# Per-sample adapter projection, expert-gated LoRA layer and residual add

A Trainium2 kernel in raw Bass, and a series of changes to it. Each change is traced through the code, then its result is given.

For each of eight batch elements, the tensor engine computes y in eight 128-row chunks from the selected adapter weight (`stage1_chunk`). It then multiplies y by the joined LoRA-A, router and base matrices (`stage2`) and adds the gated LoRA-B product. Scalar makes the rounded `float32r` high part of each operand and vector the remainder, so each product is taken as three `float32r` partial products; chunks 0 and 1 of element 0 use plain float32. Vector also does the routing softmax apart from its exponential, which scalar takes, the top-8 selection and the residual sum, while the sync queue loads through slot rings such as `w_raw` and `c_raw` and stores from `res`. Ordering between and within engines is by counted semaphores, for example `w_hi_done`, `w_lo_done`, `c_lo_done` and `y_ps_done`.

## The reference

~~~python
import numpy as np
import jax
import jax.numpy as jnp
def _softmax(x, axis=-1):
    return jax.nn.softmax(x, axis=axis)
def _gelu(x):
    return jax.nn.gelu(x, approximate=True)
def _silu(x):
    return jax.nn.silu(x)
def _sigmoid(x):
    return jax.nn.sigmoid(x)
def _layernorm(x, axis=-1, eps=1e-05):
    m = jnp.mean(x, axis=axis, keepdims=True)
    v = jnp.var(x, axis=axis, keepdims=True)
    return (x - m) / jnp.sqrt(v + eps)
def _scatter_add(tgt, idx, src, axis=0):
    return tgt.at[idx].add(src)
def _segment_sum(src, seg, n):
    return jax.ops.segment_sum(src, seg, n)
kernel_name = 'mk_adaln_ffn_d1_seqx_r4_7b7b92'
def setup_inputs(seed: int=0):
    np.random.seed(seed)
    _w = jnp.asarray
    def _rec_inputs():
        import jax
        import jax.numpy as jnp
        _rk = jax.random.key(seed)
        x = -0.000125 + 0.9999 * jax.random.normal(jax.random.fold_in(_rk, 1), (8, 256, 1024), jnp.float32)
        _lenS = 256 - jax.random.randint(jax.random.fold_in(_rk, 7), (8,), 0, max(1, 256 // 4) + 1, jnp.int32)
        _lenS2 = 256 - jax.random.randint(jax.random.fold_in(_rk, 8), (8,), 0, max(1, 256 // 4) + 1, jnp.int32)
        itok_B_3_7 = jax.random.randint(jax.random.fold_in(_rk, 11), (8,), 3, 8, jnp.int32)
        return (x, itok_B_3_7)
    x, itok_B_3_7 = _rec_inputs()
    def _L0_cond_setup():
        import jax, jax.numpy as jnp
        import numpy as np
        MAX_LORAS, OUT, IN = (8, 1024, 1024)
        B, S = (4, 512)
        key = jax.random.key(seed)
        k1, k2, k3 = jax.random.split(key, 3)
        x = jax.random.normal(k1, (B, S, IN), dtype=jnp.float32)
        weight = jax.random.normal(k2, (MAX_LORAS, OUT, IN), dtype=jnp.float32) * 0.02
        adapter_ids = jax.random.randint(k3, (B,), 0, MAX_LORAS, dtype=jnp.int32)
        return {'x': x, 'weight': weight, 'adapter_ids': adapter_ids}
    _L0_cond_all = _L0_cond_setup()
    _L0_cond_in = {k: v for k, v in _L0_cond_all.items() if k in ('weight',)}
    del _L0_cond_all
    def _L0_ffn_setup():
        import jax, jax.numpy as jnp
        import numpy as np
        SCALING = 32.0 / 16.0
        key = jax.random.key(seed)
        ks = jax.random.split(key, 7)
        B, T, D, O, R, E = (4, 512, 1024, 1024, 16, 8)
        x = jax.random.normal(ks[0], (B, T, D), dtype=jnp.float32)
        base_W = jax.random.normal(ks[1], (O, D), dtype=jnp.float32) * D ** (-0.5)
        base_b = jax.random.normal(ks[2], (O,), dtype=jnp.float32) * 0.01
        router_W = jax.random.normal(ks[3], (2 * E - 1, D), dtype=jnp.float32) * D ** (-0.5)
        router_b = jax.random.normal(ks[4], (2 * E - 1,), dtype=jnp.float32) * 0.01
        A = jax.random.normal(ks[5], (E, R, D), dtype=jnp.float32) * D ** (-0.5)
        Bm = jax.random.normal(ks[6], (E, O, R), dtype=jnp.float32) * R ** (-0.5)
        assigned_idx = 0
        others = [i for i in range(E) if i != assigned_idx]
        expert_map = jnp.array([assigned_idx] * E + others, dtype=jnp.int32)
        return {'x': x, 'base_W': base_W, 'base_b': base_b, 'router_W': router_W, 'router_b': router_b, 'A': A, 'B': Bm, 'expert_map': expert_map}
    _L0_ffn_all = _L0_ffn_setup()
    _L0_ffn_in = {k: v for k, v in _L0_ffn_all.items() if k in ('base_W', 'base_b', 'router_W', 'router_b', 'A', 'B', 'expert_map')}
    del _L0_ffn_all
    return {'x': x, 'itok_B_3_7': itok_B_3_7, 'L0_cond_weight': _L0_cond_in['weight'], 'L0_ffn_base_W': _L0_ffn_in['base_W'], 'L0_ffn_base_b': _L0_ffn_in['base_b'], 'L0_ffn_router_W': _L0_ffn_in['router_W'], 'L0_ffn_router_b': _L0_ffn_in['router_b'], 'L0_ffn_A': _L0_ffn_in['A'], 'L0_ffn_B': _L0_ffn_in['B'], 'L0_ffn_expert_map': _L0_ffn_in['expert_map']}
def reference(x, itok_B_3_7, L0_cond_weight, L0_ffn_base_W, L0_ffn_base_b, L0_ffn_router_W, L0_ffn_router_b, L0_ffn_A, L0_ffn_B, L0_ffn_expert_map):
    import jax
    import jax.numpy as jnp
    def _L0_cond_ref(x, weight, adapter_ids):
        import jax, jax.numpy as jnp
        import numpy as np
        MAX_LORAS, OUT, IN = (8, 1024, 1024)
        B, S = (4, 512)
        w = weight[adapter_ids]
        return jnp.einsum('bsi,boi->bso', x, w)
    def _L0_ffn_ref(x, base_W, base_b, router_W, router_b, A, B, expert_map):
        import jax, jax.numpy as jnp
        import numpy as np
        SCALING = 32.0 / 16.0
        E = A.shape[0]
        base_out = jnp.einsum('btd,od->bto', x, base_W) + base_b
        logits = jnp.einsum('btd,nd->btn', x, router_W) + router_b
        probs = jax.nn.softmax(logits, axis=-1)
        topk_p, topk_i = jax.lax.top_k(probs, E)
        mapped = expert_map[topk_i]
        onehot = (mapped[..., None] == jnp.arange(E)).astype(x.dtype)
        w = jnp.einsum('btk,btke->bte', topk_p, onehot)
        h = jnp.einsum('btd,erd->bter', x, A)
        lora = jnp.einsum('bter,eor->bto', h * w[..., None], B) * SCALING
        return base_out + lora
    x = x + _L0_ffn_ref(_L0_cond_ref(x, L0_cond_weight, itok_B_3_7), L0_ffn_base_W, L0_ffn_base_b, L0_ffn_router_W, L0_ffn_router_b, L0_ffn_A, L0_ffn_B, L0_ffn_expert_map)
    return x
_drawn_inputs = setup_inputs
def setup_inputs(seed=0):
    import zlib
    import numpy as np
    out = dict(_drawn_inputs(seed))
    spreads = {}
    factors = {'L0_ffn_base_b': 7.376, 'L0_ffn_router_b': 4.883}
    for name, (base, spread) in spreads.items():
        noise = np.random.default_rng([zlib.crc32(name.encode()), seed]).standard_normal(out[name].shape)
        drawn = base * np.exp(spread * noise) if base else spread * noise
        out[name] = jnp.asarray(drawn.astype(out[name].dtype))
    for name, factor in factors.items():
        out[name] = (out[name] * factor).astype(out[name].dtype)
    return out
~~~

## The kernel

This version passes the check below.

~~~python
from contextlib import ExitStack
import concourse.bass as bass
from concourse import mybir
F32 = mybir.dt.float32
F32R = mybir.dt.float32r
I32 = mybir.dt.int32
ALU = mybir.AluOpType
ACT = mybir.ActivationFunctionType
AX = mybir.AxisListType
P = 128
W_SLOTS = 4
F32_CHUNKS = 2
C_SLOTS = 4
LORA_SCALE = 32.0 / 16.0
WARM_UP = 10
MARK = 3.0e38
def adaln_ffn_kernel(nc, xT, x, ids, wT, a_t, base_t, b_t, router_t, base_b, router_b, expert_map, out):
    NB, _, KC, T = xT.shape
    OC = wT.shape[1]
    D = KC * P
    NT = T // P
    ER = b_t.shape[0]
    NR = expert_map.shape[0]
    E = (NR + 1) // 2
    R = ER // E
    AR = ER + NR + 1
    NG = 3
    GROUP = (AR + D) // NG // 8 * 8 + 8
    EDGE = [0, AR + D - 2 * GROUP, AR + D - GROUP, AR + D]
    HWT = EDGE[1]
    assert EDGE[1] + P <= 512 and GROUP <= 512 and EDGE[1] > AR
    OUT = [0] + [e - AR for e in EDGE[1:]]
    CHUNK = KC * P
    PARTS = [(g, range(j, j + n)) for g, n in ((0, KC // 2), (1, 2), (2, 2)) for j in range(0, KC, n)]
    N_SHARED = 2 + len(PARTS)
    TOTAL = NB * OC
    PIECES = 4
    KP = KC // PIECES
    with ExitStack() as ctx:
        def sb(name, shape, dt=F32):
            return ctx.enter_context(nc.sbuf_tensor(name, shape, dt))
        def sem(name):
            return ctx.enter_context(nc.semaphore(name))
        w_raw = sb("w_raw", [P, W_SLOTS, KC, P])
        w_hi = sb("w_hi", [P, W_SLOTS, KC, P], F32R)
        w_lo = sb("w_lo", [P, W_SLOTS, KC, P], F32R)
        x_raw = sb("x_raw", [P, KC, T])
        x_split = sb("x_split", [P, KC, 2, T], F32R)
        y_part = sb("y_part", [P, 2, T])
        y_sum = sb("y_sum", [P, 2, T])
        y_hi = sb("y_hi", [P, KC, T], F32R)
        y_lo = sb("y_lo", [P, KC, T], F32R)
        c_raw = sb("c_raw", [P, C_SLOTS, CHUNK])
        router_raw = sb("router_raw", [P, KC, NR])
        s2_hi = sb("s2_hi", [P, KC, AR + D], F32R)
        s2_lo = sb("s2_lo", [P, KC, AR + D], F32R)
        b_hi = sb("b_hi", [P, D], F32R)
        b_lo = sb("b_lo", [P, D], F32R)
        bias = sb("bias", [P, D])
        router_bias = sb("router_bias", [P, NR])
        map_i = sb("map_i", [P, NR], I32)
        map_f = sb("map_f", [P, NR])
        expert_mask = sb("expert_mask", [P, E, NR])
        ident = sb("ident", [P, P])
        ids_sb = sb("ids_sb", [1, NB], I32)
        res = sb("res", [P, NT, D])
        logits = sb("logits", [P, NT, NR])
        shift = sb("shift", [P, NT, NR])
        row_max = sb("row_max", [P, NT])
        prob = sb("prob", [P, NT, NR])
        row_sum = sb("row_sum", [P, NT])
        inv_sum = sb("inv_sum", [P, NT])
        top8 = sb("top8", [P, NT, 8])
        marked = sb("marked", [P, NT, NR])
        picked = sb("picked", [P, NT, NR])
        by_expert = sb("by_expert", [P, NT, E, NR])
        gate = sb("gate", [P, NT, E])
        gate_n = sb("gate_n", [P, NT, E])
        hw = sb("hw", [P, NT, ER])
        hwt_hi = sb("hwt_hi", [P, NT, P], F32R)
        hwt_lo = sb("hwt_lo", [P, NT, P], F32R)
        y_ps = ctx.enter_context(nc.psum_tensor("y_ps", [P, 2, 512], F32))
        s2_ps = ctx.enter_context(nc.psum_tensor("s2_ps", [P, NG, NT, 512], F32))
        ids_in = sem("ids_in")
        x0_in = [sem(f"x0_in{j}") for j in range(PIECES)]
        w0_in = [sem(f"w0_in{j}") for j in range(PIECES)]
        x_in = sem("x_in")
        w_in = [sem(f"w_in{s}") for s in range(W_SLOTS)]
        c_in = [sem(f"c_in{s}") for s in range(C_SLOTS)]
        router_in = sem("router_in")
        small_in = sem("small_in")
        res_in = [sem(f"res_in{t}") for t in range(NT)]
        stored = [sem(f"stored{t}") for t in range(NT)]
        x0_hi_done = sem("x0_hi_done")
        x0_lo_done = sem("x0_lo_done")
        x_hi_done = sem("x_hi_done")
        x_lo_done = sem("x_lo_done")
        w_hi_done = sem("w_hi_done")
        w_lo_done = sem("w_lo_done")
        c_hi_done = sem("c_hi_done")
        c_lo_done = sem("c_lo_done")
        router_hi_done = sem("router_hi_done")
        router_lo_done = sem("router_lo_done")
        pad_done = sem("pad_done")
        ident_done = sem("ident_done")
        y_ps_done = sem("y_ps_done")
        y_part_done = sem("y_part_done")
        y_sum_done = sem("y_sum_done")
        y_hi_done = sem("y_hi_done")
        y_lo_done = sem("y_lo_done")
        y_free = sem("y_free")
        ar_done = sem("ar_done")
        shifted = sem("shifted")
        exp_done = sem("exp_done")
        hw_done = sem("hw_done")
        hwt_done = sem("hwt_done")
        hwt_hi_done = sem("hwt_hi_done")
        hwt_lo_done = sem("hwt_lo_done")
        s2_ps_done = sem("s2_ps_done")
        out_done = sem("out_done")
        res_biased = sem("res_biased")
        chain_done = sem("chain_done")
        gate_done = sem("gate_done")
        mask_done = sem("mask_done")
        block = ctx.enter_context(nc.Block())
        SHARED_AT = {o: o - 2 for o in range(2, OC)}
        def w_uses(m, slot):
            return m if slot == 0 else m + 1
        def split(b, o):
            return OC * b + o - F32_CHUNKS + 1
        def shared(c):
            raw = c_raw[:, c % C_SLOTS, :]
            if c == 0:
                return a_t, raw.rearrange("p (k e) -> p k e", k=KC), s2_hi[:, :, 0:ER], s2_lo[:, :, 0:ER]
            if c == N_SHARED - 1:
                return b_t, raw, b_hi[:, :], b_lo[:, :]
            g, ks = PARTS[c - 1]
            n = OUT[g + 1] - OUT[g]
            k = slice(ks.start, ks.stop)
            cols = slice(AR + OUT[g], AR + OUT[g + 1])
            return (base_t[:, k, OUT[g]:OUT[g + 1]], raw[:, 0:len(ks) * n].rearrange("p (k n) -> p k n", n=n),
                    s2_hi[:, k, cols], s2_lo[:, k, cols])
        @block.sync
        def _(sp):
            sp.dma_start(ids_sb[:, :], ids).then_inc(ids_in, 16)
            def adapter(b):
                return sp.value_load(ids_sb[0:1, bass.ds(b, 1)], min_val=0, max_val=wT.shape[0] - 1)
            def load_x0(j):
                k = slice(j * KP, (j + 1) * KP)
                sp.dma_start(x_raw[:, k, :], xT[0, :, k, :]).then_inc(x0_in[j], 16)
            def load_w(a, o, slot):
                sp.dma_start(w_raw[:, slot, :, :], wT[bass.ds(a, 1), o].rearrange("a p k o -> (a p) k o")).then_inc(w_in[slot], 16)
            def load_shared(c):
                if c >= C_SLOTS:
                    sp.wait_ge(c_lo_done, c - C_SLOTS + 1)
                src, raw, _, _ = shared(c)
                sp.dma_start(raw, src).then_inc(c_in[c % C_SLOTS], 16)
            def load_res(b, t, first=False):
                if not first:
                    sp.wait_ge(stored[t], 16 * b)
                sp.dma_start(res[:, t, :], x[b, t * P:(t + 1) * P, :] if first else
                             x[bass.ds(b, 1), t * P:(t + 1) * P, :].rearrange("b p d -> (b p) d")).then_inc(res_in[t], 16)
            def store(b, t, group_runs):
                for g0, g1 in group_runs:
                    sp.wait_ge(out_done, NG * (NT * b + t) + g1)
                    cols = slice(OUT[g0], OUT[g1])
                    dst = out[b, t * P:(t + 1) * P, cols] if isinstance(b, int) else \
                        out[bass.ds(b, 1), t * P:(t + 1) * P, cols].rearrange("b p d -> (b p) d")
                    sp.dma_start(dst, res[:, t, cols]).then_inc(stored[t], 16)
            def element(b, last=False):
                if not last:
                    sp.wait_ge(x_lo_done, 2 * b)
                    sp.dma_start(x_raw[:, :, :], xT[bass.ds(b + 1, 1)].rearrange("b p k t -> (b p) k t")).then_inc(x_in, 16)
                this = adapter(b)
                nxt = None if last else adapter(b + 1)
                for o in range(OC):
                    if o == 0 or not last:
                        sp.wait_ge(w_lo_done, split(b, 3 + o))
                        load_w(this if o == 0 else nxt, (OC - 1 + o) % OC, (OC - 1 + o) % W_SLOTS)
                    if o in (2, 3):
                        load_res(b, o - 2)
                for t in range(NT):
                    store(b, t, [(0, 2), (2, 3)] if last and t == NT - 1 else [(0, NG)])
            load_x0(0)
            load_x0(1)
            sp.wait_ge(ids_in, 16)
            id0 = adapter(0)
            for j in range(PIECES):
                k = slice(j * KP, (j + 1) * KP)
                sp.dma_start(w_raw[:, 0, k, :], wT[bass.ds(id0, 1), 0, :, k, :].rearrange("a p k o -> (a p) k o")).then_inc(w0_in[j], 16)
                if j + 2 < PIECES:
                    load_x0(j + 2)
            for o in range(1, W_SLOTS):
                load_w(id0, o, o)
            for o in range(W_SLOTS, OC):
                if o - W_SLOTS < F32_CHUNKS:
                    sp.wait_ge(y_ps_done, o - W_SLOTS + 1)
                else:
                    sp.wait_ge(w_lo_done, split(0, o - W_SLOTS))
                load_w(id0, o, o % W_SLOTS)
                if o == W_SLOTS:
                    sp.dma_start(router_raw[:, :, :], router_t).then_inc(router_in, 16)
                load_shared(o - W_SLOTS)
            for src, dst in ((expert_map, map_i), (router_b, router_bias), (base_b, bias)):
                sp.dma_start(dst[:, :], src.rearrange("(a n) -> a n", a=1).to_broadcast([P, src.shape[0]])).then_inc(small_in, 16)
            for c in range(4, N_SHARED - 1):
                load_shared(c)
            load_shared(N_SHARED - 1)
            sp.wait_ge(x0_lo_done, PIECES)
            sp.wait_ge(y_ps_done, F32_CHUNKS)
            sp.dma_start(x_raw[:, :, :], xT[1]).then_inc(x_in, 16)
            id1 = adapter(1)
            for o in range(OC - 1):
                sp.wait_ge(w_lo_done, split(0, OC + o - W_SLOTS))
                load_w(id1, o, o % W_SLOTS)
                if o in (4, 5):
                    load_res(0, o - 4, first=True)
            for t in range(NT):
                store(0, t, [(0, NG)])
            with sp.Fori(1, NB - 1) as b:
                element(b)
            element(NB - 1, last=True)
            for t in range(NT):
                sp.wait_ge(stored[t], 16 * (NB + (t == NT - 1)))
        @block.scalar
        def _(act):
            def shared_hi(c):
                act.wait_ge(c_in[c % C_SLOTS], 16 * (c // C_SLOTS + 1))
                _, raw, hi, _ = shared(c)
                nc.scalar.copy(hi, raw).then_inc(c_hi_done, 1)
            def adapter_hi(b, o, reused=True):
                slot = o % W_SLOTS
                act.wait_ge(w_in[slot], 16 * w_uses((OC // W_SLOTS) * b + o // W_SLOTS, slot))
                if reused:
                    act.wait_ge(y_ps_done, OC * b + o - W_SLOTS + 1)
                nc.scalar.copy(w_hi[:, slot, :, :], w_raw[:, slot, :, :]).then_inc(w_hi_done, 1)
            def make_y_part(b, o, first=False):
                act.wait_ge(y_ps_done, OC * b + o + 1)
                if not first or o >= F32_CHUNKS + 2:
                    act.wait_ge(y_sum_done, OC * b + o - 1)
                nc.scalar.copy(y_part[:, o % 2, :], y_ps[:, o % 2, T:2 * T]).then_inc(y_part_done, 1)
            def make_y_hi(b, o, first=False):
                act.wait_ge(y_sum_done, OC * b + o + 1)
                if o == 0 and not first:
                    act.wait_ge(y_free, b)
                nc.scalar.copy(y_hi[:, o, :], y_sum[:, o % 2, :]).then_inc(y_hi_done, 1)
            def x_hi(b):
                act.wait_ge(x_in, 16 * (b + 1))
                for g in range(2):
                    k = slice(g * KC // 2, (g + 1) * KC // 2)
                    nc.scalar.copy(x_split[:, k, 0, :], x_raw[:, k, :]).then_inc(x_hi_done, 1)
            def exponential(b):
                act.wait_ge(shifted, b + 1)
                nc.scalar.activation(prob[:, :, :], shift[:, :, :], ACT.Exp).then_inc(exp_done, 1)
            def make_hwt_hi(b):
                act.wait_ge(hwt_done, b + 1)
                nc.scalar.copy(hwt_hi[:, :, :], s2_ps[:, 0, :, HWT:HWT + P]).then_inc(hwt_hi_done, 1)
            def element(b, last=False):
                for o in range(OC):
                    make_y_part(b, o)
                    more = not last or o + W_SLOTS < OC
                    if more and o < OC - 1:
                        adapter_hi(b, o + W_SLOTS)
                    make_y_hi(b, o)
                    if more and o == OC - 1:
                        adapter_hi(b, o + W_SLOTS)
                if not last:
                    x_hi(b)
                exponential(b)
                make_hwt_hi(b)
            for j in range(PIECES):
                k = slice(j * KP, (j + 1) * KP)
                act.wait_ge(x0_in[j], 16)
                nc.scalar.copy(x_split[:, k, 0, :], x_raw[:, k, :]).then_inc(x0_hi_done, 1)
            make_y_hi(0, 0, first=True)
            for o in range(F32_CHUNKS, W_SLOTS):
                adapter_hi(0, o, reused=False)
            for o in range(1, OC):
                if o >= F32_CHUNKS:
                    make_y_part(0, o, first=True)
                if o < F32_CHUNKS:
                    make_y_hi(0, o, first=True)
                if o + 3 < OC:
                    adapter_hi(0, o + 3, reused=o + 3 - W_SLOTS >= F32_CHUNKS)
                if o == 1:
                    act.wait_ge(router_in, 16)
                    nc.scalar.copy(s2_hi[:, :, ER:ER + NR], router_raw[:, :, :]).then_inc(router_hi_done, 1)
                if o >= F32_CHUNKS:
                    make_y_hi(0, o, first=True)
                if o in SHARED_AT:
                    shared_hi(SHARED_AT[o])
            for c in range(len(SHARED_AT), N_SHARED - 1):
                shared_hi(c)
            exponential(0)
            shared_hi(N_SHARED - 1)
            x_hi(0)
            make_hwt_hi(0)
            for o in range(OC, OC + W_SLOTS):
                adapter_hi(0, o)
            with act.Fori(1, NB - 1) as b:
                element(b)
            element(NB - 1, last=True)
        @block.vector
        def _(dve):
            def shared_lo(c):
                dve.wait_ge(c_hi_done, c + 1)
                _, raw, hi, lo = shared(c)
                nc.vector.tensor_tensor(lo, raw, hi, ALU.subtract).then_inc(c_lo_done, 1)
            def adapter_lo(b, o):
                slot = o % W_SLOTS
                dve.wait_ge(w_hi_done, split(b, o))
                nc.vector.tensor_tensor(w_lo[:, slot, :, :], w_raw[:, slot, :, :], w_hi[:, slot, :, :],
                                        ALU.subtract).then_inc(w_lo_done, 1)
            def x_lo(b, g):
                k = slice(g * KC // 2, (g + 1) * KC // 2)
                dve.wait_ge(x_hi_done, 2 * b + g + 1)
                nc.vector.tensor_tensor(x_split[:, k, 1, :], x_raw[:, k, :], x_split[:, k, 0, :],
                                        ALU.subtract).then_inc(x_lo_done, 1)
            def make_y_lo(b, o):
                dve.wait_ge(y_hi_done, OC * b + o + 1)
                nc.vector.tensor_tensor(y_lo[:, o, :], y_sum[:, o % 2, :], y_hi[:, o, :],
                                        ALU.subtract).then_inc(y_lo_done, 1)
            def per_tile(ap, n):
                return ap.rearrange("p (t n) -> p t n", t=1).to_broadcast([P, NT, n])
            def routing(b):
                at = 11 * b
                dve.wait_ge(ar_done, b + 1)
                nc.vector.tensor_tensor(logits[:, :, :], s2_ps[:, 0, :, ER:ER + NR], per_tile(router_bias[:, :], NR),
                                        ALU.add).then_inc(chain_done, 1)
                dve.wait_ge(chain_done, at + 1)
                nc.vector.tensor_reduce(row_max[:, :], logits[:, :, :], AX.X, ALU.max).then_inc(chain_done, 1)
                for t in range(NT):
                    nc.vector.max(top8[:, t, :], logits[:, t, :]).then_inc(chain_done, 1)
                dve.wait_ge(chain_done, at + 4)
                nc.vector.tensor_tensor(shift[:, :, :], logits[:, :, :],
                                        row_max[:, :].rearrange("p (t n) -> p t n", n=1).to_broadcast([P, NT, NR]),
                                        ALU.subtract).then_inc(shifted, 1)
                for t in range(NT):
                    nc.vector.match_replace(marked[:, t, :], top8[:, t, :], logits[:, t, :], MARK).then_inc(chain_done, 1)
                dve.wait_ge(exp_done, b + 1)
                nc.vector.tensor_reduce(row_sum[:, :], prob[:, :, :], AX.X, ALU.add).then_inc(chain_done, 1)
                dve.wait_ge(chain_done, at + 6)
                for t in range(NT):
                    nc.vector.scalar_tensor_tensor(out=picked[:, t, :], in0=marked[:, t, :], scalar=row_max[:, t:t + 1],
                                                   in1=prob[:, t, :], op0=ALU.is_gt, op1=ALU.mult).then_inc(chain_done, 1)
                dve.wait_ge(chain_done, at + 9)
                nc.vector.tensor_tensor(by_expert[:, :, :, :],
                                        picked[:, :, :].rearrange("p t (e n) -> p t e n", e=1).to_broadcast([P, NT, E, NR]),
                                        expert_mask[:, :, :].rearrange("p (t e) n -> p t e n", t=1).to_broadcast([P, NT, E, NR]),
                                        ALU.mult).then_inc(chain_done, 1)
                nc.vector.reciprocal(inv_sum[:, :], row_sum[:, :]).then_inc(chain_done, 1)
                dve.wait_ge(chain_done, at + 10)
                nc.vector.tensor_reduce(gate[:, :, :], by_expert[:, :, :, :], AX.X, ALU.add).then_inc(gate_done, 1)
                dve.wait_ge(gate_done, 2 * b + 1)
                nc.vector.scalar_tensor_tensor(out=gate_n[:, :, :], in0=gate[:, :, :], scalar=LORA_SCALE,
                                               in1=inv_sum[:, :].rearrange("p (t n) -> p t n", n=1).to_broadcast([P, NT, E]),
                                               op0=ALU.mult, op1=ALU.mult).then_inc(gate_done, 1)
                dve.wait_ge(gate_done, 2 * b + 2)
                nc.vector.tensor_tensor(hw[:, :, :].rearrange("p t (e r) -> p t e r", e=E),
                                        s2_ps[:, 0, :, 0:ER].rearrange("p t (e r) -> p t e r", e=E),
                                        gate_n[:, :, :].rearrange("p t (e r) -> p t e r", r=1).to_broadcast([P, NT, E, R]),
                                        ALU.mult).then_inc(hw_done, 1)
            def add_bias(b):
                for t in range(NT):
                    dve.wait_ge(res_in[t], 16 * (b + 1))
                    nc.vector.tensor_tensor(res[:, t, :], res[:, t, :], bias[:, :], ALU.add).then_inc(res_biased, 1)
            def make_hwt_lo(b):
                dve.wait_ge(hwt_hi_done, b + 1)
                nc.vector.tensor_tensor(hwt_lo[:, :, :], s2_ps[:, 0, :, HWT:HWT + P], hwt_hi[:, :, :],
                                        ALU.subtract).then_inc(hwt_lo_done, 1)
            def output(b):
                for t in range(NT):
                    dve.wait_ge(res_biased, NT * b + t + 1)
                    for g in range(NG):
                        dve.wait_ge(s2_ps_done, NG * (NT * b + t) + g + 1)
                        cols = slice(OUT[g], OUT[g + 1])
                        skip = AR if g == 0 else 0
                        nc.vector.tensor_tensor(res[:, t, cols], s2_ps[:, g, t, skip:skip + OUT[g + 1] - OUT[g]],
                                                res[:, t, cols], ALU.add).then_inc(out_done, 1)
            def make_y_sum(b, o):
                dve.wait_ge(y_part_done, split(b, o))
                nc.vector.tensor_tensor(y_sum[:, o % 2, :], y_ps[:, o % 2, 0:T], y_part[:, o % 2, :],
                                        ALU.add).then_inc(y_sum_done, 1)
            def element(b, last=False):
                for o in range(OC):
                    make_y_sum(b, o)
                    more = not last or o + W_SLOTS - 1 < OC
                    if more and o < OC - 1:
                        adapter_lo(b, o + W_SLOTS - 1)
                    make_y_lo(b, o)
                    if more and o == OC - 1:
                        adapter_lo(b, o + W_SLOTS - 1)
                if not last:
                    x_lo(b, 0)
                    x_lo(b, 1)
                routing(b)
                add_bias(b)
                make_hwt_lo(b)
                output(b)
            for j in range(PIECES):
                k = slice(j * KP, (j + 1) * KP)
                dve.wait_ge(x0_hi_done, j + 1)
                nc.vector.tensor_tensor(x_split[:, k, 1, :], x_raw[:, k, :], x_split[:, k, 0, :],
                                        ALU.subtract).then_inc(x0_lo_done, 1)
            steps = [("w2", ""), ("w3", ""), ("w4", ""), ("w5", "w6"), ("c0", "w7"), ("c1", "c2"), ("c3", ""), ("", "c4")]
            def split_lo(what):
                if what:
                    n = int(what[1:])
                    adapter_lo(0, n) if what[0] == "w" else shared_lo(n)
            for o, (before, after) in enumerate(steps):
                if o < F32_CHUNKS:
                    dve.wait_ge(y_ps_done, o + 1)
                    nc.vector.tensor_copy(y_sum[:, o, :], y_ps[:, o, 0:T]).then_inc(y_sum_done, 1)
                else:
                    make_y_sum(0, o)
                split_lo(before)
                make_y_lo(0, o)
                split_lo(after)
                if o == 2:
                    dve.wait_ge(router_hi_done, 1)
                    nc.vector.tensor_tensor(s2_lo[:, :, ER:ER + NR], router_raw[:, :, :], s2_hi[:, :, ER:ER + NR],
                                            ALU.subtract).then_inc(router_lo_done, 1)
            for c in range(5, N_SHARED - 1):
                shared_lo(c)
            dve.wait_ge(small_in, 48)
            nc.vector.tensor_copy(map_f[:, :], map_i[:, :]).then_inc(mask_done, 1)
            dve.wait_ge(mask_done, 1)
            for e in range(E):
                nc.vector.tensor_scalar(expert_mask[:, e, :], map_f[:, :], float(e), None, ALU.is_equal).then_inc(mask_done, 1)
            dve.wait_ge(mask_done, 1 + E)
            routing(0)
            shared_lo(N_SHARED - 1)
            x_lo(0, 0)
            make_hwt_lo(0)
            x_lo(0, 1)
            for o in range(OC, OC + W_SLOTS - 1):
                adapter_lo(0, o)
            add_bias(0)
            output(0)
            with dve.Fori(1, NB - 1) as b:
                element(b)
            element(NB - 1, last=True)
        @block.tensor
        def _(pe):
            def stage1_chunk(b, o):
                slot = o % W_SLOTS
                pe.wait_ge(w_lo_done, split(b, o))
                pe.wait_ge(y_sum_done, OC * b + o - 1)
                for k in range(KC):
                    nc.tensor.matmul(y_ps[:, o % 2, :], w_hi[:, slot, k, :],
                                     x_split[:, k, :, :].rearrange("p s t -> p (s t)"), start=(k == 0), stop=False)
                    mm = nc.tensor.matmul(y_ps[:, o % 2, 0:T], w_lo[:, slot, k, :], x_split[:, k, 0, :],
                                          start=False, stop=(k == KC - 1))
                mm.then_inc(y_ps_done, 1)
            def stage1_float32(o):
                if o > 0:
                    pe.wait_ge(w_in[o], 16)
                for k in range(KC):
                    if o == 0 and k % KP == 0:
                        pe.wait_ge(x0_in[k // KP], 16)
                        pe.wait_ge(w0_in[k // KP], 16)
                    mm = nc.tensor.matmul(y_ps[:, o, 0:T], w_raw[:, o, k, :], x_raw[:, k, :], start=(k == 0), stop=(k == KC - 1))
                mm.then_inc(y_ps_done, 1)
            def group(b, t, g, first=False, y_last=None):
                if not first:
                    pe.wait_ge(out_done, NG * (NT * (b - 1) + t) + g + 1)
                cols = slice(EDGE[g], EDGE[g + 1])
                dst = s2_ps[:, g, t, 0:EDGE[g + 1] - EDGE[g]]
                for k in range(KC):
                    if first and t == 0:
                        for c, (part, ks) in enumerate(PARTS):
                            if part == g and k == ks.start:
                                pe.wait_ge(c_lo_done, c + 2)
                    if y_last is not None and k == KC - 1:
                        pe.wait_ge(y_lo_done, y_last)
                    hi, lo = (y[:, k, t * P:(t + 1) * P] for y in (y_hi, y_lo))
                    nc.tensor.matmul(dst, hi, s2_hi[:, k, cols], start=(k == 0), stop=False)
                    nc.tensor.matmul(dst, hi, s2_lo[:, k, cols], start=False, stop=False)
                    mm = nc.tensor.matmul(dst, lo, s2_hi[:, k, cols], start=False, stop=(g == 0 and k == KC - 1))
                return mm
            def lora_b(t, g):
                dst = s2_ps[:, g, t, (AR if g == 0 else 0):EDGE[g + 1] - EDGE[g]]
                cols = slice(OUT[g], OUT[g + 1])
                skip = g == 0
                nc.tensor.matmul(dst, hwt_hi[:, t, :], b_hi[:, cols], start=False, stop=False, skip_group_check=skip)
                nc.tensor.matmul(dst, hwt_hi[:, t, :], b_lo[:, cols], start=False, stop=False, skip_group_check=skip)
                nc.tensor.matmul(dst, hwt_lo[:, t, :], b_hi[:, cols], start=False, stop=True,
                                 skip_group_check=skip).then_inc(s2_ps_done, 1)
            def stage2(b, first=False):
                if first:
                    pe.wait_ge(router_lo_done, 1)
                    pe.wait_ge(pad_done, 2)
                pe.wait_ge(y_lo_done, OC * (b + 1) - 1)
                group(b, 0, 0, first, y_last=OC * (b + 1))
                group(b, 1, 0, first).then_inc(ar_done, 1)
                group(b, 0, 1, first)
                group(b, 0, 2, first)
                pe.wait_ge(hw_done, b + 1)
                for t in range(NT):
                    mm = nc.tensor.matmul(s2_ps[:, 0, t, HWT:HWT + P], hw[:, t, :], ident[:, :], is_transpose=True,
                                          start=False, stop=True, skip_group_check=True)
                mm.then_inc(hwt_done, 1)
                group(b, 1, 1, first)
                if first:
                    pe.wait_ge(c_lo_done, N_SHARED)
                pe.wait_ge(hwt_lo_done, b + 1)
                for g in range(NG):
                    lora_b(0, g)
                for g in range(NG - 1):
                    lora_b(1, g)
                group(b, 1, 2, first).then_inc(y_free, 1)
                lora_b(1, 2)
            def element(b):
                pe.wait_ge(x_lo_done, 2 * b)
                for o in range(OC):
                    stage1_chunk(b, o)
                stage2(b)
            pe.wait_ge(ident_done, 2)
            for i in range(WARM_UP):
                nc.tensor.matmul(s2_ps[:, 2, 1, 0:P], ident[:, :], ident[:, :], start=True, stop=True)
            for o in range(F32_CHUNKS):
                stage1_float32(o)
            pe.wait_ge(x0_lo_done, PIECES)
            for o in range(F32_CHUNKS, OC):
                stage1_chunk(0, o)
            stage2(0, first=True)
            with pe.Fori(1, NB - 1) as b:
                element(b)
            element(NB - 1)
        @block.gpsimd
        def _(pool):
            nc.gpsimd.memset(ident[:, :], 0.0).then_inc(ident_done, 1)
            pool.wait_ge(ident_done, 1)
            nc.gpsimd.affine_select(out=ident[:, :], in_=ident[:, :], compare_op=ALU.not_equal, fill=1.0, base=0,
                                    pattern=[[-1, P]], channel_multiplier=1).then_inc(ident_done, 1)
            nc.gpsimd.memset(s2_hi[:, :, AR - 1:AR].bitcast(F32), 0.0).then_inc(pad_done, 1)
            nc.gpsimd.memset(s2_lo[:, :, AR - 1:AR].bitcast(F32), 0.0).then_inc(pad_done, 1)
def kernel(x, itok_B_3_7, L0_cond_weight, L0_ffn_base_W, L0_ffn_base_b, L0_ffn_router_W, L0_ffn_router_b,
           L0_ffn_A, L0_ffn_B, L0_ffn_expert_map):
    import numpy as np
    import concourse.bacc as bacc
    from concourse.bass_utils import run_bass_kernel_spmd
    nc = bacc.Bacc("TRN2", target_bir_lowering=False, num_devices=1)
    NB, T, D = x.shape
    NA = L0_cond_weight.shape[0]
    E, R, _ = L0_ffn_A.shape
    NR = L0_ffn_router_W.shape[0]
    KC = D // P
    x, cond, base, a, bm, router = (np.asarray(v) for v in (x, L0_cond_weight, L0_ffn_base_W, L0_ffn_A, L0_ffn_B, L0_ffn_router_W))
    arrays = {
        "xT": x.reshape(NB, T, KC, P).transpose(0, 3, 2, 1),
        "x": x,
        "ids": np.asarray(itok_B_3_7).reshape(1, NB),
        "wT": cond.reshape(NA, KC, P, KC, P).transpose(0, 1, 4, 3, 2),
        "a_t": a.reshape(E * R, KC, P).transpose(2, 1, 0),
        "base_t": base.reshape(D, KC, P).transpose(2, 1, 0),
        "b_t": bm.transpose(0, 2, 1).reshape(E * R, D),
        "router_t": router.reshape(NR, KC, P).transpose(2, 1, 0),
        "base_b": np.asarray(L0_ffn_base_b),
        "router_b": np.asarray(L0_ffn_router_b),
        "expert_map": np.asarray(L0_ffn_expert_map),
    }
    arrays = {name: np.ascontiguousarray(v) for name, v in arrays.items()}
    args = [nc.dram_tensor(f"in_{name}", v.shape, mybir.dt.from_np(v.dtype), kind="ExternalInput").ap() for name, v in arrays.items()]
    args.append(nc.dram_tensor("out", (NB, T, D), F32, kind="ExternalOutput").ap())
    adaln_ffn_kernel(nc, *args)
    result = run_bass_kernel_spmd(nc, [{f"in_{name}": v for name, v in arrays.items()}], core_ids=[0])
    return result.results[0]["out"]
~~~

## The check

Each version is built for the chip and then run in the instruction-level simulator with its race detector on. The run must end, and the outputs must be finite and agree with the reference within bounds. A version can fail by a data race (a PSUM bank conflict among them), a semaphore race, a deadlock, NaN or inf, wrong values, a read of memory that it has not written, or a refusal by the build. The simulator fills memory that was never written with NaN and refuses most reads of bytes that still belong to an earlier tile.

## Change 1, to the kernel above

~~~diff
--- before.py
+++ after.py
@@ -12,7 +12,7 @@
 F32_CHUNKS = 2
 C_SLOTS = 4
 LORA_SCALE = 32.0 / 16.0
-WARM_UP = 10
+WARM_UP = 8
 MARK = 3.0e38
 def adaln_ffn_kernel(nc, xT, x, ids, wT, a_t, base_t, b_t, router_t, base_b, router_b, expert_map, out):
     NB, _, KC, T = xT.shape
@@ -62,10 +62,10 @@
         map_f = sb("map_f", [P, NR])
         expert_mask = sb("expert_mask", [P, E, NR])
         ident = sb("ident", [P, P])
+        warm = sb("warm", [P, 512], mybir.dt.bfloat16)
         ids_sb = sb("ids_sb", [1, NB], I32)
         res = sb("res", [P, NT, D])
         logits = sb("logits", [P, NT, NR])
-        shift = sb("shift", [P, NT, NR])
         row_max = sb("row_max", [P, NT])
         prob = sb("prob", [P, NT, NR])
         row_sum = sb("row_sum", [P, NT])
@@ -192,23 +192,25 @@
                     load_x0(j + 2)
             for o in range(1, W_SLOTS):
                 load_w(id0, o, o)
+            sp.dma_start(router_raw[:, :, :], router_t).then_inc(router_in, 16)
+            load_shared(0)
             for o in range(W_SLOTS, OC):
                 if o - W_SLOTS < F32_CHUNKS:
                     sp.wait_ge(y_ps_done, o - W_SLOTS + 1)
                 else:
                     sp.wait_ge(w_lo_done, split(0, o - W_SLOTS))
                 load_w(id0, o, o % W_SLOTS)
-                if o == W_SLOTS:
-                    sp.dma_start(router_raw[:, :, :], router_t).then_inc(router_in, 16)
-                load_shared(o - W_SLOTS)
+                if o < W_SLOTS + 2:
+                    load_shared(o - W_SLOTS + 1)
             for src, dst in ((expert_map, map_i), (router_b, router_bias), (base_b, bias)):
                 sp.dma_start(dst[:, :], src.rearrange("(a n) -> a n", a=1).to_broadcast([P, src.shape[0]])).then_inc(small_in, 16)
-            for c in range(4, N_SHARED - 1):
+            for c in range(3, 8):
                 load_shared(c)
-            load_shared(N_SHARED - 1)
             sp.wait_ge(x0_lo_done, PIECES)
             sp.wait_ge(y_ps_done, F32_CHUNKS)
             sp.dma_start(x_raw[:, :, :], xT[1]).then_inc(x_in, 16)
+            for c in range(8, N_SHARED):
+                load_shared(c)
             id1 = adapter(1)
             for o in range(OC - 1):
                 sp.wait_ge(w_lo_done, split(0, OC + o - W_SLOTS))
@@ -272,30 +274,27 @@
                 k = slice(j * KP, (j + 1) * KP)
                 act.wait_ge(x0_in[j], 16)
                 nc.scalar.copy(x_split[:, k, 0, :], x_raw[:, k, :]).then_inc(x0_hi_done, 1)
-            make_y_hi(0, 0, first=True)
             for o in range(F32_CHUNKS, W_SLOTS):
                 adapter_hi(0, o, reused=False)
-            for o in range(1, OC):
+            act.wait_ge(router_in, 16)
+            nc.scalar.copy(s2_hi[:, :, ER:ER + NR], router_raw[:, :, :]).then_inc(router_hi_done, 1)
+            for o in range(OC):
                 if o >= F32_CHUNKS:
                     make_y_part(0, o, first=True)
-                if o < F32_CHUNKS:
-                    make_y_hi(0, o, first=True)
-                if o + 3 < OC:
-                    adapter_hi(0, o + 3, reused=o + 3 - W_SLOTS >= F32_CHUNKS)
-                if o == 1:
-                    act.wait_ge(router_in, 16)
-                    nc.scalar.copy(s2_hi[:, :, ER:ER + NR], router_raw[:, :, :]).then_inc(router_hi_done, 1)
-                if o >= F32_CHUNKS:
-                    make_y_hi(0, o, first=True)
+                if o + W_SLOTS < OC:
+                    adapter_hi(0, o + W_SLOTS, reused=o >= F32_CHUNKS)
+                make_y_hi(0, o, first=True)
                 if o in SHARED_AT:
                     shared_hi(SHARED_AT[o])
             for c in range(len(SHARED_AT), N_SHARED - 1):
                 shared_hi(c)
             exponential(0)
+            x_hi(0)
             shared_hi(N_SHARED - 1)
-            x_hi(0)
+            for o in range(OC, OC + W_SLOTS - 2):
+                adapter_hi(0, o)
             make_hwt_hi(0)
-            for o in range(OC, OC + W_SLOTS):
+            for o in range(OC + W_SLOTS - 2, OC + W_SLOTS):
                 adapter_hi(0, o)
             with act.Fori(1, NB - 1) as b:
                 element(b)
@@ -402,25 +401,24 @@
                 dve.wait_ge(x0_hi_done, j + 1)
                 nc.vector.tensor_tensor(x_split[:, k, 1, :], x_raw[:, k, :], x_split[:, k, 0, :],
                                         ALU.subtract).then_inc(x0_lo_done, 1)
-            steps = [("w2", ""), ("w3", ""), ("w4", ""), ("w5", "w6"), ("c0", "w7"), ("c1", "c2"), ("c3", ""), ("", "c4")]
-            def split_lo(what):
-                if what:
-                    n = int(what[1:])
-                    adapter_lo(0, n) if what[0] == "w" else shared_lo(n)
-            for o, (before, after) in enumerate(steps):
+            for o in range(F32_CHUNKS, W_SLOTS - 1):
+                adapter_lo(0, o)
+            for o in range(OC):
                 if o < F32_CHUNKS:
                     dve.wait_ge(y_ps_done, o + 1)
                     nc.vector.tensor_copy(y_sum[:, o, :], y_ps[:, o, 0:T]).then_inc(y_sum_done, 1)
                 else:
                     make_y_sum(0, o)
-                split_lo(before)
+                if o + W_SLOTS - 1 < OC:
+                    adapter_lo(0, o + W_SLOTS - 1)
                 make_y_lo(0, o)
-                split_lo(after)
+                if o in SHARED_AT:
+                    shared_lo(SHARED_AT[o])
                 if o == 2:
                     dve.wait_ge(router_hi_done, 1)
                     nc.vector.tensor_tensor(s2_lo[:, :, ER:ER + NR], router_raw[:, :, :], s2_hi[:, :, ER:ER + NR],
                                             ALU.subtract).then_inc(router_lo_done, 1)
-            for c in range(5, N_SHARED - 1):
+            for c in range(len(SHARED_AT), N_SHARED - 1):
                 shared_lo(c)
             dve.wait_ge(small_in, 48)
             nc.vector.tensor_copy(map_f[:, :], map_i[:, :]).then_inc(mask_done, 1)
@@ -429,12 +427,13 @@
                 nc.vector.tensor_scalar(expert_mask[:, e, :], map_f[:, :], float(e), None, ALU.is_equal).then_inc(mask_done, 1)
             dve.wait_ge(mask_done, 1 + E)
             routing(0)
+            x_lo(0, 0)
+            x_lo(0, 1)
             shared_lo(N_SHARED - 1)
-            x_lo(0, 0)
+            adapter_lo(0, OC)
+            adapter_lo(0, OC + 1)
             make_hwt_lo(0)
-            x_lo(0, 1)
-            for o in range(OC, OC + W_SLOTS - 1):
-                adapter_lo(0, o)
+            adapter_lo(0, OC + 2)
             add_bias(0)
             output(0)
             with dve.Fori(1, NB - 1) as b:
~~~

The change reorders the first element's loads and splits on the sync, scalar and vector queues, drops `steps`, and edits `WARM_UP` and the buffer list. Two things are to be checked: whether the waits in `load_shared` can all be met under the new orders of `shared_hi` and `shared_lo`, and whether every buffer that `routing` and `exponential` name, such as `shift` and `prob`, is allocated.

Vector splits chunks 0 to 5 in steps 2 to 7, then 6 to 10, then 11 after `routing(0)`; scalar keeps the same order. `load_shared(c)` waits for `c_lo_done` >= `c - 3`. Load 4 is thus released in step 2, load 8 by chunk 4 in step 6, and load 11 by chunk 7, so these waits can be met.

`prob` keeps its `sb` line. The line for `shift` is gone, while `routing` and `exponential` still name it. Those bodies run only after `nc.Block()`, behind every `sb` call, so allocation comes first.

The diff adds `warm`, 1024 bytes per partition. `w_raw` through `bias` take 198,112 bytes, and `router_bias` through `hwt_hi` take 14,124 with `warm` and without `shift`, together 212,236 before any padding. The Trainium skill's page "SBUF — State Buffer" gives 224 KiB less 16 KiB of descriptor scratch, about 212,992. At most 756 bytes remain when `hwt_lo` asks for 2 × 128 × 4 = 1024, so its allocation cannot be made and the build stops there, before the missing `shift`.

Verdict: the build refuses it.

Result: the version was refused by the build.

~~~text
AssertionError: ran out of SBUF while allocating tensor hwt_lo (dt.float32r[128, 2, 128]); need 1024B, have 480B (base=228864, top=229344)
  line 565, in kernel: adaln_ffn_kernel(nc, *args)
  line 81, in adaln_ffn_kernel: hwt_lo = sb("hwt_lo", [P, NT, P], F32R)
  line 41, in sb: return ctx.enter_context(nc.sbuf_tensor(name, shape, dt))
~~~

## Change 2, to the kernel above

~~~diff
--- before.py
+++ after.py
@@ -192,6 +192,8 @@
                     load_x0(j + 2)
             for o in range(1, W_SLOTS):
                 load_w(id0, o, o)
+            sp.dma_start(router_raw[:, :, :], router_t).then_inc(router_in, 16)
+            load_shared(0)
             for o in range(W_SLOTS, OC):
                 if o - W_SLOTS < F32_CHUNKS:
                     sp.wait_ge(y_ps_done, o - W_SLOTS + 1)
@@ -402,25 +404,24 @@
                 dve.wait_ge(x0_hi_done, j + 1)
                 nc.vector.tensor_tensor(x_split[:, k, 1, :], x_raw[:, k, :], x_split[:, k, 0, :],
                                         ALU.subtract).then_inc(x0_lo_done, 1)
-            steps = [("w2", ""), ("w3", ""), ("w4", ""), ("w5", "w6"), ("c0", "w7"), ("c1", "c2"), ("c3", ""), ("", "c4")]
-            def split_lo(what):
-                if what:
-                    n = int(what[1:])
-                    adapter_lo(0, n) if what[0] == "w" else shared_lo(n)
-            for o, (before, after) in enumerate(steps):
+            for o in range(F32_CHUNKS, W_SLOTS - 1):
+                adapter_lo(0, o)
+            for o in range(OC):
                 if o < F32_CHUNKS:
                     dve.wait_ge(y_ps_done, o + 1)
                     nc.vector.tensor_copy(y_sum[:, o, :], y_ps[:, o, 0:T]).then_inc(y_sum_done, 1)
                 else:
                     make_y_sum(0, o)
-                split_lo(before)
+                if F32_CHUNKS <= o + 2 < OC:
+                    adapter_lo(0, o + 2)
                 make_y_lo(0, o)
-                split_lo(after)
                 if o == 2:
                     dve.wait_ge(router_hi_done, 1)
                     nc.vector.tensor_tensor(s2_lo[:, :, ER:ER + NR], router_raw[:, :, :], s2_hi[:, :, ER:ER + NR],
                                             ALU.subtract).then_inc(router_lo_done, 1)
-            for c in range(5, N_SHARED - 1):
+                if o - 1 in SHARED_AT:
+                    shared_lo(SHARED_AT[o - 1])
+            for c in range(len(SHARED_AT) - 1, N_SHARED - 1):
                 shared_lo(c)
             dve.wait_ge(small_in, 48)
             nc.vector.tensor_copy(map_f[:, :], map_i[:, :]).then_inc(mask_done, 1)
~~~

The change puts a `router_raw` load and `load_shared(0)` before the sync queue's chunk loop and replaces the vector engine's `steps` table with computed `adapter_lo` and `shared_lo` calls. Two things are to be checked: whether the `adapter_lo` before the vector loop can finish given where scalar places `make_y_hi(0, 0)`, and whether each `c_in` count identifies the chunk then in its `c_raw` slot.

`range(F32_CHUNKS, W_SLOTS - 1)` holds only 2, so `adapter_lo(0, 2)` stands before the vector loop and waits for `w_hi_done` >= 1. Scalar raises that in `adapter_hi(0, 2)`, behind `make_y_hi(0, 0, first=True)`, which waits for `y_sum_done` >= 1. The copy that raises `y_sum_done` is in vector's loop, behind `adapter_lo(0, 2)`. The two queues wait on each other.

`load_shared(0)` is called before the chunk loop and again at `o` = 4. `c_in[0]` therefore reaches 32 on chunk 0 alone, and the 32 that `shared_hi(4)` takes for chunk 4 no longer identifies it.

The line `if o == W_SLOTS:` also still loads `router_raw`. Sync reaches it after `y_ps_done` >= 1, which tensor gives from raw operands without scalar or vector. No wait on `router_in` separates the two loads, and the Trainium skill's page "DMA: Bandwidth & Descriptors" says that one queue does not order their writes. Sync meets this unordered pair on `router_raw` before the repeated `load_shared(0)`, and the stuck queues do not hold it back.

Verdict: it fails with a data race.

Result: the version failed with a data race.

~~~text
RaceCondition: Single-core race (core 0)
WRITE(router_raw) without proper synchronization with prior op WRITE(router_raw) that updates router_in to 16, but this WRITE only waited on router_in >= 0. Both are SDMA packets (numbered per (queue, engine) ring, over the whole run, in the order their producers registered them): prior is packets on HWDGE queue of SP (qSPDynamicHW) engines 0,1,2,3,4,5,6,7,8,9,10,11,12,13,14,15 (#12 on engine 0); current is packets on HWDGE queue of SP (qSPDynamicHW) engines 0,1,2,3,4,5,6,7,8,9,10,11,12,13,14,15 (#15 on engine 0): same ring (engine 0), but no packet from #12 up to (not including) #15 carries D [cut]
[cut]
~~~

## Change 3, to the kernel above

~~~diff
--- before.py
+++ after.py
@@ -402,25 +402,22 @@
                 dve.wait_ge(x0_hi_done, j + 1)
                 nc.vector.tensor_tensor(x_split[:, k, 1, :], x_raw[:, k, :], x_split[:, k, 0, :],
                                         ALU.subtract).then_inc(x0_lo_done, 1)
-            steps = [("w2", ""), ("w3", ""), ("w4", ""), ("w5", "w6"), ("c0", "w7"), ("c1", "c2"), ("c3", ""), ("", "c4")]
-            def split_lo(what):
-                if what:
-                    n = int(what[1:])
-                    adapter_lo(0, n) if what[0] == "w" else shared_lo(n)
-            for o, (before, after) in enumerate(steps):
+            for o in range(OC):
                 if o < F32_CHUNKS:
                     dve.wait_ge(y_ps_done, o + 1)
                     nc.vector.tensor_copy(y_sum[:, o, :], y_ps[:, o, 0:T]).then_inc(y_sum_done, 1)
                 else:
                     make_y_sum(0, o)
-                split_lo(before)
+                if F32_CHUNKS <= o + 2 < OC:
+                    adapter_lo(0, o + 2)
                 make_y_lo(0, o)
-                split_lo(after)
                 if o == 2:
                     dve.wait_ge(router_hi_done, 1)
                     nc.vector.tensor_tensor(s2_lo[:, :, ER:ER + NR], router_raw[:, :, :], s2_hi[:, :, ER:ER + NR],
                                             ALU.subtract).then_inc(router_lo_done, 1)
-            for c in range(5, N_SHARED - 1):
+                if o - 1 in SHARED_AT:
+                    shared_lo(SHARED_AT[o - 1])
+            for c in range(len(SHARED_AT) - 1, N_SHARED - 1):
                 shared_lo(c)
             dve.wait_ge(small_in, 48)
             nc.vector.tensor_copy(map_f[:, :], map_i[:, :]).then_inc(mask_done, 1)
~~~

The change replaces the vector engine's `steps` table with `adapter_lo(0, o + 2)` before `make_y_lo` and `shared_lo(SHARED_AT[o - 1])` at the end of each step. Two things are to be checked: whether `adapter_lo` and `adapter_hi` advance without a circular wait through `y_sum_done` and `y_ps_done`, and whether `shared_lo` covers each chunk once, in the order that `c_lo_done` waits assume.

From `o` = 2, `make_y_sum(0, o)` needs scalar's `make_y_part(0, o)` and so `y_ps_done` >= `o + 1`. Tensor's chunk `o` waits for `w_lo_done` >= `o - 1` and `y_sum_done` >= `o - 1`, both raised in vector step `o - 2`. `adapter_lo(0, o + 2)` waits for `w_hi_done` >= `o + 1`. Steps 0 and 1 get it right after `make_y_hi(0, 0)`, which needs only the copy opening step 0. Later steps get it from scalar's trip `o - 1`, which needs no sum beyond step `o - 1`. `make_y_lo(0, o)` needs the sum that opened its own step, and the `shared_lo` that ends a step needs scalar's trip `o - 1`. Each of these waits points backwards, so no circle forms.

`SHARED_AT` maps 2 to 7 onto 0 to 5. `o - 1` for `o` from 3 to 7 gives chunks 0 to 4; the next loop gives 5 to 10, and `shared_lo(N_SHARED - 1)` gives 11. Twelve increments in order make `c_lo_done` = `c + 1` mean chunk c. `load_shared(c)` waits for `c - 3`, the slot's previous chunk, whose `shared_lo` followed its `shared_hi`. `group` waits for `c + 2` for part c, which is chunk `c + 1`.

Verdict: it passes the check.

Result: the version passed the check.

## Change 4, on top of change 3

~~~diff
--- before.py
+++ after.py
@@ -272,21 +272,16 @@
                 k = slice(j * KP, (j + 1) * KP)
                 act.wait_ge(x0_in[j], 16)
                 nc.scalar.copy(x_split[:, k, 0, :], x_raw[:, k, :]).then_inc(x0_hi_done, 1)
-            make_y_hi(0, 0, first=True)
             for o in range(F32_CHUNKS, W_SLOTS):
                 adapter_hi(0, o, reused=False)
-            for o in range(1, OC):
+            act.wait_ge(router_in, 16)
+            nc.scalar.copy(s2_hi[:, :, ER:ER + NR], router_raw[:, :, :]).then_inc(router_hi_done, 1)
+            for o in range(OC):
                 if o >= F32_CHUNKS:
                     make_y_part(0, o, first=True)
-                if o < F32_CHUNKS:
-                    make_y_hi(0, o, first=True)
-                if o + 3 < OC:
-                    adapter_hi(0, o + 3, reused=o + 3 - W_SLOTS >= F32_CHUNKS)
-                if o == 1:
-                    act.wait_ge(router_in, 16)
-                    nc.scalar.copy(s2_hi[:, :, ER:ER + NR], router_raw[:, :, :]).then_inc(router_hi_done, 1)
-                if o >= F32_CHUNKS:
-                    make_y_hi(0, o, first=True)
+                if o + W_SLOTS < OC:
+                    adapter_hi(0, o + W_SLOTS, reused=o >= F32_CHUNKS)
+                make_y_hi(0, o, first=True)
                 if o in SHARED_AT:
                     shared_hi(SHARED_AT[o])
             for c in range(len(SHARED_AT), N_SHARED - 1):
~~~

The change moves the scalar engine's router copy before its first-element loop and, within that loop, issues `adapter_hi(0, o + W_SLOTS)` ahead of `make_y_hi`. Two things are to be checked: whether `router_in` and the `w_in` counts can be reached before the `y_hi_done` increments now behind them, and whether the `reused` argument makes `adapter_hi` wait wherever `w_hi` still has a matmul reader.

Sync loads `router_raw` at `o` = 4, after `y_ps_done` >= 1. Tensor raises that from `w_raw` and `x_raw`, behind only `ident_done`, `x0_in` and `w0_in`, so scalar's `router_in` wait needs no `y_hi_done`. Trips 0 and 1 ask for `w_in[0]` 16 and `w_in[1]` 32; those loads follow `y_ps_done` 1 and 2, both from the float32 chunks. Trips 2 and 3 ask for `w_in[2]` and `w_in[3]` at 32. Those loads follow `w_lo_done` 1 and 2, from `adapter_lo(0, 2)` and `adapter_lo(0, 3)` in vector steps 0 and 1. These need only `y_hi_done` 1, which trip 0 gives. Each count is reached before the `make_y_hi` placed behind it.

`reused` is false for chunks 4 and 5, which fill `w_hi` slots 0 and 1. `stage1_float32` reads `w_raw`, so no matmul has read those slots. Chunks 6 and 7 pass `reused=True` and wait for `y_ps_done` 3 and 4, which are chunks 2 and 3, the last readers of slots 2 and 3. `adapter_lo` for 6 and 7 follows these through `w_hi_done`, so `w_lo` is covered too.

Verdict: it passes the check.

Result: the version passed the check.
